# A change to a kernel

A Trainium2 kernel in Tile for eight cores. Each change is traced through the code before it is run; then its result is given, and at the end why.

## The reference

~~~python
import numpy as np
import jax
import jax.numpy as jnp
def _softmax(x, axis=-1):
    return jax.nn.softmax(x, axis=axis)
def _gelu(x):
    return jax.nn.gelu(x, approximate=True)
def _silu(x):
    return jax.nn.silu(x)
def _sigmoid(x):
    return jax.nn.sigmoid(x)
def _layernorm(x, axis=-1, eps=1e-05):
    m = jnp.mean(x, axis=axis, keepdims=True)
    v = jnp.var(x, axis=axis, keepdims=True)
    return (x - m) / jnp.sqrt(v + eps)
def _scatter_add(tgt, idx, src, axis=0):
    return tgt.at[idx].add(src)
def _segment_sum(src, seg, n):
    return jax.ops.segment_sum(src, seg, n)
kernel_name = 'mk_seq_postln_d1_jaxref_r4_151869'
def setup_float32(seed: int=0):
    np.random.seed(seed)
    _w = jnp.asarray
    def _L0_attn_setup():
        import jax, jax.numpy as jnp
        import numpy as np
        D = 512
        HQ = 16
        HKV = 4
        HEAD_DIM = D // HQ
        REP = HQ // HKV
        key = jax.random.key(0)
        kx, kq, kk, kv, ko = jax.random.split(key, 5)
        B, S = (2, 512)
        scale = 1.0 / np.sqrt(D)
        return {'x': jax.random.normal(kx, (B, S, D), dtype=jnp.float32), 'Wq': jax.random.normal(kq, (D, HQ * HEAD_DIM), dtype=jnp.float32) * scale, 'Wk': jax.random.normal(kk, (D, HKV * HEAD_DIM), dtype=jnp.float32) * scale, 'Wv': jax.random.normal(kv, (D, HKV * HEAD_DIM), dtype=jnp.float32) * scale, 'Wo': jax.random.normal(ko, (D, D), dtype=jnp.float32) * scale}
    _L0_attn_in = _L0_attn_setup()
    def _L0_ffn_setup():
        import jax, jax.numpy as jnp
        import numpy as np
        QMAX = 127.0
        QMIN = -128.0
        key = jax.random.key(0)
        k1, k2, k3 = jax.random.split(key, 3)
        B, N, D, O = (4, 1024, 512, 512)
        x = jax.random.normal(k1, (B, N, D), dtype=jnp.float32)
        weight = jax.random.normal(k2, (O, D), dtype=jnp.float32)
        bias = jax.random.normal(k3, (O,), dtype=jnp.float32)
        return {'x': x, 'weight': weight, 'bias': bias}
    _L0_ffn_in = _L0_ffn_setup()
    _d = {'L0_attn_x': _L0_attn_in['x'], 'L0_attn_Wq': _L0_attn_in['Wq'], 'L0_attn_Wk': _L0_attn_in['Wk'], 'L0_attn_Wv': _L0_attn_in['Wv'], 'L0_attn_Wo': _L0_attn_in['Wo'], 'L0_ffn_weight': _L0_ffn_in['weight'], 'L0_ffn_bias': _L0_ffn_in['bias']}
    _x0 = _d['L0_attn_x']
    _d['L0_attn_x'] = jax.random.normal(jax.random.fold_in(jax.random.key(0), 1), (8, 512, 512), dtype=_x0.dtype)
    del _x0
    return _d
def reference_float32(L0_attn_x, L0_attn_Wq, L0_attn_Wk, L0_attn_Wv, L0_attn_Wo, L0_ffn_weight, L0_ffn_bias):
    def _L0_attn_ref(x, Wq, Wk, Wv, Wo):
        import jax, jax.numpy as jnp
        import numpy as np
        D = 512
        HQ = 16
        HKV = 4
        HEAD_DIM = D // HQ
        REP = HQ // HKV
        B, S, _ = x.shape
        q = (x @ Wq).reshape(B, S, HQ, HEAD_DIM).transpose(0, 2, 1, 3)
        k = (x @ Wk).reshape(B, S, HKV, HEAD_DIM).transpose(0, 2, 1, 3)
        v = (x @ Wv).reshape(B, S, HKV, HEAD_DIM).transpose(0, 2, 1, 3)
        k = jnp.repeat(k, REP, axis=1)
        v = jnp.repeat(v, REP, axis=1)
        scores = jnp.einsum('bhqd,bhkd->bhqk', q, k) / jnp.sqrt(jnp.asarray(HEAD_DIM, dtype=x.dtype))
        attn = jax.nn.softmax(scores, axis=-1)
        out = jnp.einsum('bhqk,bhkd->bhqd', attn, v)
        out = out.transpose(0, 2, 1, 3).reshape(B, S, HQ * HEAD_DIM)
        return out @ Wo
    def _L0_ffn_ref(x, weight, bias):
        import jax, jax.numpy as jnp
        import numpy as np
        QMAX = 127.0
        QMIN = -128.0
        w_max = jnp.clip(jnp.max(jnp.abs(weight), axis=1, keepdims=True), 1e-08, None)
        w_scale = w_max / QMAX
        w_q = jnp.clip(jnp.round(weight / w_scale), QMIN, QMAX).astype(jnp.int8)
        w_scale = w_scale.squeeze(1).astype(jnp.float32)
        x_max = jnp.max(jnp.abs(x), axis=2, keepdims=True)
        x_scale = jnp.maximum(x_max / QMAX, 1e-12)
        x_q = jnp.clip(jnp.round(x / x_scale), QMIN, QMAX).astype(jnp.int8)
        acc = jnp.einsum('bnd,od->bno', x_q.astype(jnp.int32), w_q.astype(jnp.int32))
        y = acc.astype(jnp.float32) * x_scale.astype(jnp.float32) * w_scale[None, None, :]
        y = y + bias
        return y.astype(x.dtype)
    x = L0_attn_x
    x = _layernorm(x + _L0_attn_ref(x, L0_attn_Wq, L0_attn_Wk, L0_attn_Wv, L0_attn_Wo), axis=-1)
    x = _layernorm(x + _L0_ffn_ref(x, L0_ffn_weight, L0_ffn_bias), axis=-1)
    return x
_drawn_inputs = setup_float32
def setup_float32(seed=0):
    import zlib
    import numpy as np
    out = dict(_drawn_inputs(seed))
    spreads = {}
    factors = {}
    for name, (base, spread) in spreads.items():
        noise = np.random.default_rng([zlib.crc32(name.encode()), seed]).standard_normal(out[name].shape)
        drawn = base * np.exp(spread * noise) if base else spread * noise
        out[name] = jnp.asarray(drawn.astype(out[name].dtype))
    for name, factor in factors.items():
        out[name] = (out[name] * factor).astype(out[name].dtype)
    return out
def setup_inputs():
    return {k: jnp.asarray(v).astype(jnp.bfloat16) for k, v in setup_float32(0).items()}
def reference(**inputs):
    out = reference_float32(**{k: v.astype(jnp.float32) for k, v in inputs.items()})
    return jax.tree.map(lambda v: v.astype(jnp.bfloat16), out)
~~~

## The kernel

This version passes the check below.

~~~python
import concourse.bass as bass
from concourse import mybir
from concourse.masks import make_identity
from concourse.libnrt import PhysicalAddress, get_dma_mask_from_physical, logical_to_physical_core_id
BF = mybir.dt.bfloat16
F16 = mybir.dt.float16
F32 = mybir.dt.float32
ALU = mybir.AluOpType
ACTF = mybir.ActivationFunctionType
AX = mybir.AxisListType
POOL = mybir.EngineType.Pool
SP = mybir.EngineType.SP
S = 512
D = 512
P = 128
G = 4
T = 4
HD = 32
NCH = 4
MAGIC = 1536.0
SCALE = 1.0 / (32.0 ** 0.5)
def input_shard_spec():
    return {"L0_attn_x": (("core_a", "core_b", "hbm"), None, None)}
def kernel(tc, ins, outs):
    nc = tc.nc
    x = ins["L0_attn_x"]
    wq, wk, wv, wo = (ins["L0_attn_W" + n] for n in "qkvo")
    wf, bias = ins["L0_ffn_weight"], ins["L0_ffn_bias"]
    out = outs[0]
    with (
        tc.sbuf_pool(name="const", bufs=1) as cp,
        tc.sbuf_pool(name="work", bufs=2) as wp,
        tc.sbuf_pool(name="pp", bufs=2) as ppool,
        tc.psum_pool(name="scps", bufs=2) as scp,
        tc.psum_pool(name="ops", bufs=2) as op_,
        tc.psum_pool(name="mmps", bufs=2) as mp,
    ):
        x_sb = cp.tile([P, NCH, D], BF, name="x_sb")
        wq_sb = cp.tile([P, 4, G, T, HD], BF, name="wq_sb")
        wk_sb = cp.tile([P, 4, P], BF, name="wk_sb")
        wv_sb = cp.tile([P, 4, P], BF, name="wv_sb")
        wo_sb = cp.tile([P, 4, D], BF, name="wo_sb")
        wf_sb = cp.tile([P, 4, D], BF, name="wf_sb")
        bias_sb = cp.tile([P, D], BF, name="bias_sb")
        xr = x[0].rearrange("(c p) d -> p c d", p=P)
        wqr = wq.rearrange("(c p) n -> p c n", p=P)
        for c in range(NCH):
            nc.sync.dma_start(out=x_sb[:, c, :], in_=xr[:, c, :])
        for h in range(2):
            nc.scalar.dma_start(
                out=wq_sb[:, 2 * h:2 * h + 2].rearrange("p c g t d -> p c (g t d)"),
                in_=wqr[:, 2 * h:2 * h + 2, :],
            )
        nc.scalar.dma_start(out=wk_sb[:], in_=wk.rearrange("(c p) n -> p c n", p=P))
        nc.sync.dma_start(out=wv_sb[:], in_=wv.rearrange("(c p) n -> p c n", p=P))
        nc.sync.dma_start(
            out=bias_sb[:], in_=bias.rearrange("(o n) -> o n", o=1).broadcast_to([P, D])
        )
        nc.sync.dma_start(out=wf_sb[:], in_=wf.rearrange("(c p) n -> p c n", p=P))
        nc.sync.dma_start(out=wo_sb[:], in_=wo.rearrange("(c p) n -> p c n", p=P))
        zer = cp.tile([P, D], BF, name="zer")
        nc.vector.memset(zer[:], 0.0)
        ident = cp.tile([P, P], BF, name="ident")
        make_identity(nc, ident[:])
        ident16 = cp.tile([P, P], F16, name="ident16")
        nc.vector.tensor_copy(ident16[:], ident[:])
        va = cp.tile([P, 4, G, HD + 1], BF, name="va")
        nc.gpsimd.memset(va[:], 1.0)
        mhalf = cp.tile([P, 1], F32, name="mhalf")
        nc.vector.memset(mhalf[:], -0.5)
        tbl = cp.tile([P, 1], F32, name="tbl")
        nc.scalar.activation(tbl[:], zer[:, 0:1], ACTF.Exp)
        wps = mp.tile([P, D], F32, name="wps", tag="mm")
        for i in range(8):
            nc.tensor.matmul(wps[:], zer[:, 0:P], zer[:], start=True, stop=True)
        xT = cp.tile([P, 4, S], BF, name="xT")
        def x_transpose(c):
            tp = scp.tile([P, 4, P], BF, name="tp", tag="sc")
            for dc in range(4):
                nc.tensor.transpose(tp[:, dc, :], x_sb[:, c, dc * P:(dc + 1) * P], ident[:])
            nc.vector.tensor_copy(xT[:, 0:2, c * P:(c + 1) * P], tp[:, 0:2])
            nc.scalar.copy(xT[:, 2:4, c * P:(c + 1) * P], tp[:, 2:4])
        kT = cp.tile([P, S], BF, name="kT")
        def make_k(h):
            kps = op_.tile([P, 256], F32, name="kps", tag="ops")
            sl = slice(h * 256, (h + 1) * 256)
            for dc in range(4):
                nc.tensor.matmul(kps[:], wk_sb[:, dc, :], xT[:, dc, sl], start=dc == 0, stop=dc == 3)
            (nc.scalar.copy if h == 0 else nc.vector.tensor_copy)(kT[:, sl], kps[:])
        wqp = cp.tile([P, 4, T, G, HD], BF, name="wqp")
        q = cp.tile([P, NCH, T, P], BF, name="q")
        def make_q(c):
            qps = mp.tile([P, T, P], F32, name="qps", tag="mm")
            for t in range(T):
                for dc in range(4):
                    nc.tensor.matmul(
                        qps[:, t, :],
                        wqp[:, dc, t].rearrange("p g d -> p (g d)"),
                        xT[:, dc, c * P:(c + 1) * P],
                        start=dc == 0,
                        stop=dc == 3,
                    )
            nc.vector.tensor_copy(q[:, c], qps[:])
        def make_v():
            vps = mp.tile([P, 4, P], F32, name="vps", tag="mm")
            for tt in range(4):
                for dc in range(4):
                    nc.tensor.matmul(
                        vps[:, tt, :],
                        xT[:, dc, tt * P:(tt + 1) * P],
                        wv_sb[:, dc, :],
                        start=dc == 0,
                        stop=dc == 3,
                    )
            nc.vector.tensor_copy(
                va[:, :, :, 0:HD], vps[:].rearrange("p k (g d) -> p k g d", g=G)
            )
        x_transpose(0)
        for dc in range(4):
            nc.vector.tensor_copy(wqp[:, dc], wq_sb[:, dc].rearrange("p g t d -> p t g d"))
        x_transpose(1)
        make_q(0)
        make_k(0)
        x_transpose(2)
        x_transpose(3)
        make_k(1)
        wT = cp.tile([P, 4, D], BF, name="wT")
        def prep_w():
            wmx = cp.tile([P, 4], F32, name="wmx")
            wsc = cp.tile([P, 4], F32, name="wsc")
            wiv = cp.tile([P, 4], F32, name="wiv")
            for oc in range(4):
                nc.vector.tensor_reduce(
                    wmx[:, oc:oc + 1], wf_sb[:, oc, :], axis=AX.X, op=ALU.max, apply_absolute_value=True
                )
            nc.vector.tensor_scalar(wsc[:], wmx[:], 1e-8, 1.0 / 127.0, op0=ALU.max, op1=ALU.mult)
            nc.vector.reciprocal(wiv[:], wsc[:])
            for oc in range(4):
                t1 = wp.tile([P, D], F16, name="wt1")
                nc.gpsimd.tensor_scalar(
                    t1[:], wf_sb[:, oc, :], wiv[:, oc:oc + 1], MAGIC, op0=ALU.mult, op1=ALU.add
                )
                t2 = wp.tile([P, D], BF, name="wt2")
                nc.gpsimd.tensor_scalar(
                    t2[:], t1[:], -MAGIC, wsc[:, oc:oc + 1], op0=ALU.add, op1=ALU.mult
                )
                tp = mp.tile([P, 4, P], BF, name="wtp", tag="mm")
                for dc in range(4):
                    nc.tensor.transpose(tp[:, dc, :], t2[:, dc * P:(dc + 1) * P], ident[:])
                nc.vector.tensor_copy(wT[:, :, oc * P:(oc + 1) * P], tp[:])
        every = cp.tile([P, NCH, 8, D], BF, name="every")
        fin = [cp.tile([P, D], BF, name=f"fin{c}") for c in range(NCH)]
        def attn(c):
            pt = ppool.tile([P, 2, 4, 2, T, P], BF, name="pt")
            o_sb = wp.tile([P, 2, 8, HD], BF, name="o_sb")
            for i in range(2):
                ops = op_.tile([P, 8, HD + 1], F32, name="ops", tag="ops")
                for kt in range(4):
                    sc = scp.tile([P, 2, 512], F32, name="sc", tag="sc")
                    for j in range(2):
                        gs = slice((2 * i + j) * HD, (2 * i + j + 1) * HD)
                        nc.tensor.matmul(
                            sc[:, j, :],
                            kT[gs, kt * P:(kt + 1) * P],
                            q[gs, c].rearrange("p t q -> p (t q)"),
                            start=True,
                            stop=True,
                        )
                    nc.scalar.activation(
                        pt[:, i, kt].rearrange("p j t q -> p j (t q)"),
                        sc[:],
                        ACTF.Exp,
                        scale=SCALE,
                    )
                if c == 0 and i == 0:
                    make_v()
                for j in range(2):
                    for t in range(T):
                        for kt in range(4):
                            nc.tensor.matmul(
                                ops[:, j * T + t, :],
                                pt[:, i, kt, j, t, :],
                                va[:, kt, 2 * i + j, :],
                                start=kt == 0,
                                stop=kt == 3,
                            )
                ri = wp.tile([P, 8, 1], F32, name=f"ri{i}")
                nc.vector.reciprocal(ri[:], ops[:, :, HD:HD + 1])
                nc.vector.tensor_tensor(
                    o_sb[:, i], ops[:, :, 0:HD], ri[:].broadcast_to([P, 8, HD]), op=ALU.mult
                )
            return o_sb
        def rstd_of(mv, nm):
            ve = wp.tile([P, 1], F32, name=nm + "ve")
            nc.vector.tensor_scalar_add(ve[:], mv[:, 1:2], 1e-5)
            rs = wp.tile([P, 1], F32, name=nm + "rs")
            nc.gpsimd.tensor_tensor(rs[:], ve[:], mhalf[:], op=ALU.pow)
            return rs
        def post(c, o_sb, last):
            otp = mp.tile([P, 4, P], BF, name="otp", tag="mm")
            of = o_sb[:].rearrange("p b h d -> p (b h d)")
            for fc in range(4):
                nc.tensor.transpose(otp[:, fc, :], of[:, fc * P:(fc + 1) * P], ident[:])
            oT = wp.tile([P, 4, P], BF, name="oT")
            nc.vector.tensor_copy(oT[:], otp[:])
            aps = mp.tile([P, D], F32, name="aps", tag="mm")
            nc.tensor.matmul(aps[:], ident[:], x_sb[:, c, :], start=True, stop=False)
            for fc in range(4):
                nc.tensor.matmul(aps[:], oT[:, fc, :], wo_sb[:, fc, :], start=False, stop=fc == 3)
            st = wp.tile([P, 6], F32, name="st")
            nc.vector.bn_stats(st[:], aps[:])
            mv = wp.tile([P, 2], F32, name="mv")
            nc.vector.bn_aggr(mv[:], st[:])
            rs = rstd_of(mv, "a")
            x1 = wp.tile([P, D], F32, name="x1")
            nc.vector.tensor_scalar(
                x1[:], aps[:], mv[:, 0:1], rs[:], op0=ALU.subtract, op1=ALU.mult
            )
            am = wp.tile([P, 1], F32, name="am")
            nc.vector.tensor_reduce(am[:], x1[:], axis=AX.X, op=ALU.max, apply_absolute_value=True)
            xs = wp.tile([P, 1], F32, name="xs")
            nc.vector.tensor_scalar(xs[:], am[:], 1.0 / 127.0, 1e-12, op0=ALU.mult, op1=ALU.max)
            xi = wp.tile([P, 1], F32, name="xi")
            nc.vector.reciprocal(xi[:], xs[:])
            xq = wp.tile([P, D], F16, name="xq")
            (nc.vector if last else nc.gpsimd).tensor_scalar(
                xq[:], x1[:], xi[:], MAGIC, op0=ALU.mult, op1=ALU.add
            )
            x1b = wp.tile([P, D], F32, name="x1b")
            nc.gpsimd.tensor_tensor(x1b[:], x1[:], bias_sb[:], op=ALU.add)
            qtp = mp.tile([P, 4, P], F16, name="qtp", tag="mm")
            for dc in range(4):
                nc.tensor.transpose(qtp[:, dc, :], xq[:, dc * P:(dc + 1) * P], ident16[:])
            xqT = wp.tile([P, 4, P], BF, name="xqT")
            nc.vector.tensor_scalar(xqT[:], qtp[:], -MAGIC, 127.0, op0=ALU.add, op1=ALU.min)
            fps = mp.tile([P, D], F32, name="fps", tag="mm")
            for dc in range(4):
                nc.tensor.matmul(fps[:], xqT[:, dc, :], wT[:, dc, :], start=dc == 0, stop=dc == 3)
            z = wp.tile([P, D], F32, name="z")
            nc.vector.scalar_tensor_tensor(
                z[:], fps[:], xs[:], x1b[:], op0=ALU.mult, op1=ALU.add
            )
            st2 = wp.tile([P, 6], F32, name="st2")
            nc.vector.bn_stats(st2[:], z[:])
            mv2 = wp.tile([P, 2], F32, name="mv2")
            nc.vector.bn_aggr(mv2[:], st2[:])
            rs2 = rstd_of(mv2, "b")
            (nc.vector if last else nc.gpsimd).tensor_scalar(
                fin[c][:], z[:], mv2[:, 0:1], rs2[:], op0=ALU.subtract, op1=ALU.mult
            )
        o = {}
        o[0] = attn(0)
        for c in range(1, NCH):
            make_q(c)
        prep_w()
        for c in range(NCH):
            if c + 1 < NCH:
                o[c + 1] = attn(c + 1)
            post(c, o[c], c == NCH - 1)
        outr = out.rearrange("b (c p) d -> p b c d", p=P)
        with tc.collective(
            replica_groups=[list(range(8))], shared_outs=[every[:]], sems=NCH
        ) as cc:
            cc.wait_entry_barrier(synchronizes=[every[:]])
            for c in range(NCH):
                for arm in tc.SwitchCoreId([POOL, SP], n=128):
                    me = arm.logical % 8
                    base = arm.logical - me
                    if me != 0:
                        dst = logical_to_physical_core_id(base, arm.node_id_4)
                        dpa = PhysicalAddress.from_phys(dst)
                        mask = get_dma_mask_from_physical(arm.pa.phys, dst)
                        cc.remote_dma(
                            every[:, c, me, :],
                            fin[c][:],
                            remote_sem=cc.sems[c],
                            pid=dpa.pnc,
                            routing_id=dpa.rid,
                            dma_engine_mask=mask,
                        )
                    else:
                        tot = 0
                        for r in range(1, 8):
                            src = logical_to_physical_core_id(base + r, arm.node_id_4)
                            tot += bin(get_dma_mask_from_physical(src, arm.pa.phys)).count("1")
                        cc.wait_inc(cc.sems[c], tot, acquire=[every[:, c]])
                        nc.sync.dma_start(out=outr[:, 0, c, :], in_=fin[c][:])
                        nc.sync.dma_start(out=outr[:, 1:8, c, :], in_=every[:, c, 1:8, :])
~~~

## The check

Each version is built for the chip and then run in the instruction-level simulator with its race detector on. The run must end, and the outputs must be finite and agree with the reference within bounds. A version can fail by a data race, a semaphore race, a deadlock, NaN or inf, wrong values, a read of memory that it has not written, or a refusal by the build. The simulator fills memory that was never written with NaN and refuses most reads of bytes that still belong to an earlier tile. Tile gives a tile its slot at its first write; tiles of one tag take their slots in the order in which the code first writes them, while other ready work may be reordered; a deadlock over slots is found when the kernel is built.

## Change 1, to the kernel above

~~~diff
--- before.py
+++ after.py
@@ -31,9 +31,7 @@
         tc.sbuf_pool(name="const", bufs=1) as cp,
         tc.sbuf_pool(name="work", bufs=2) as wp,
         tc.sbuf_pool(name="pp", bufs=2) as ppool,
-        tc.psum_pool(name="scps", bufs=2) as scp,
-        tc.psum_pool(name="ops", bufs=2) as op_,
-        tc.psum_pool(name="mmps", bufs=2) as mp,
+        tc.psum_pool(name="ps", bufs=1) as psp,
     ):
         x_sb = cp.tile([P, NCH, D], BF, name="x_sb")
         wq_sb = cp.tile([P, 4, G, T, HD], BF, name="wq_sb")
@@ -42,221 +40,330 @@
         wo_sb = cp.tile([P, 4, D], BF, name="wo_sb")
         wf_sb = cp.tile([P, 4, D], BF, name="wf_sb")
         bias_sb = cp.tile([P, D], BF, name="bias_sb")
-        xr = x[0].rearrange("(c p) d -> p c d", p=P)
-        wqr = wq.rearrange("(c p) n -> p c n", p=P)
-        for c in range(NCH):
-            nc.sync.dma_start(out=x_sb[:, c, :], in_=xr[:, c, :])
-        for h in range(2):
-            nc.scalar.dma_start(
-                out=wq_sb[:, 2 * h:2 * h + 2].rearrange("p c g t d -> p c (g t d)"),
-                in_=wqr[:, 2 * h:2 * h + 2, :],
-            )
-        nc.scalar.dma_start(out=wk_sb[:], in_=wk.rearrange("(c p) n -> p c n", p=P))
-        nc.sync.dma_start(out=wv_sb[:], in_=wv.rearrange("(c p) n -> p c n", p=P))
-        nc.sync.dma_start(
-            out=bias_sb[:], in_=bias.rearrange("(o n) -> o n", o=1).broadcast_to([P, D])
-        )
-        nc.sync.dma_start(out=wf_sb[:], in_=wf.rearrange("(c p) n -> p c n", p=P))
-        nc.sync.dma_start(out=wo_sb[:], in_=wo.rearrange("(c p) n -> p c n", p=P))
         zer = cp.tile([P, D], BF, name="zer")
-        nc.vector.memset(zer[:], 0.0)
+        mhalf = cp.tile([P, 1], F32, name="mhalf")
+        tbl = cp.tile([P, 1], F32, name="tbl")
         ident = cp.tile([P, P], BF, name="ident")
-        make_identity(nc, ident[:])
         ident16 = cp.tile([P, P], F16, name="ident16")
-        nc.vector.tensor_copy(ident16[:], ident[:])
         va = cp.tile([P, 4, G, HD + 1], BF, name="va")
-        nc.gpsimd.memset(va[:], 1.0)
-        mhalf = cp.tile([P, 1], F32, name="mhalf")
-        nc.vector.memset(mhalf[:], -0.5)
-        tbl = cp.tile([P, 1], F32, name="tbl")
-        nc.scalar.activation(tbl[:], zer[:, 0:1], ACTF.Exp)
-        wps = mp.tile([P, D], F32, name="wps", tag="mm")
-        for i in range(8):
-            nc.tensor.matmul(wps[:], zer[:, 0:P], zer[:], start=True, stop=True)
         xT = cp.tile([P, 4, S], BF, name="xT")
-        def x_transpose(c):
-            tp = scp.tile([P, 4, P], BF, name="tp", tag="sc")
-            for dc in range(4):
-                nc.tensor.transpose(tp[:, dc, :], x_sb[:, c, dc * P:(dc + 1) * P], ident[:])
-            nc.vector.tensor_copy(xT[:, 0:2, c * P:(c + 1) * P], tp[:, 0:2])
-            nc.scalar.copy(xT[:, 2:4, c * P:(c + 1) * P], tp[:, 2:4])
         kT = cp.tile([P, S], BF, name="kT")
-        def make_k(h):
-            kps = op_.tile([P, 256], F32, name="kps", tag="ops")
+        kX = cp.tile([P, S], BF, name="kX")
+        wqp = cp.tile([P, 4, T, G, HD], BF, name="wqp")
+        qs = [cp.tile([P, T, P], BF, name=f"q{c}") for c in range(NCH)]
+        qx = [cp.tile([P, T, P], BF, name=f"qx{c}") for c in range(NCH)]
+        wT = cp.tile([P, 4, D], BF, name="wT")
+        every = cp.tile([P, NCH, 8, D], BF, name="every")
+        fin = [cp.tile([P, D], BF, name=f"fin{c}") for c in range(NCH)]
+        V, A, PE, GP = nc.vector, nc.scalar, nc.tensor, nc.gpsimd
+        ring = [0]
+        def ring_tile(shape, dt, name):
+            t = psp.tile(shape, dt, name=name, tag=f"s{ring[0] % 3}")
+            ring[0] += 1
+            return t
+        def loads():
+            xr = x[0].rearrange("(c p) d -> p c d", p=P)
+            wqr = wq.rearrange("(c p) n -> p c n", p=P)
+            for c in range(NCH):
+                nc.sync.dma_start(out=x_sb[:, c, :], in_=xr[:, c, :])
+            for h in range(2):
+                A.dma_start(
+                    out=wq_sb[:, 2 * h:2 * h + 2].rearrange("p c g t d -> p c (g t d)"),
+                    in_=wqr[:, 2 * h:2 * h + 2, :],
+                )
+            A.dma_start(out=wk_sb[:], in_=wk.rearrange("(c p) n -> p c n", p=P))
+            nc.sync.dma_start(out=wv_sb[:], in_=wv.rearrange("(c p) n -> p c n", p=P))
+            nc.sync.dma_start(out=wf_sb[:], in_=wf.rearrange("(c p) n -> p c n", p=P))
+            nc.sync.dma_start(out=wo_sb[:], in_=wo.rearrange("(c p) n -> p c n", p=P))
+            nc.sync.dma_start(
+                out=bias_sb[:], in_=bias.rearrange("(o n) -> o n", o=1).broadcast_to([P, D])
+            )
+        def x_transpose(c, tag):
+            tp = psp.tile([P, 4, P], BF, name="tp", tag=tag)
+            for dc in range(4):
+                PE.transpose(tp[:, dc, :], x_sb[:, c, dc * P:(dc + 1) * P], ident[:])
+            sl = slice(c * P, (c + 1) * P)
+            A.copy(xT[:, 2:4, sl], tp[:, 2:4])
+            V.tensor_copy(xT[:, 0:2, sl], tp[:, 0:2])
+        def k_mm(ps, h):
             sl = slice(h * 256, (h + 1) * 256)
             for dc in range(4):
-                nc.tensor.matmul(kps[:], wk_sb[:, dc, :], xT[:, dc, sl], start=dc == 0, stop=dc == 3)
-            (nc.scalar.copy if h == 0 else nc.vector.tensor_copy)(kT[:, sl], kps[:])
-        wqp = cp.tile([P, 4, T, G, HD], BF, name="wqp")
-        q = cp.tile([P, NCH, T, P], BF, name="q")
-        def make_q(c):
-            qps = mp.tile([P, T, P], F32, name="qps", tag="mm")
-            for t in range(T):
+                PE.matmul(ps, wk_sb[:, dc, :], xT[:, dc, sl], start=dc == 0, stop=dc == 3)
+        def q_mm(ps, c, ts=range(T)):
+            for t in ts:
                 for dc in range(4):
-                    nc.tensor.matmul(
-                        qps[:, t, :],
+                    PE.matmul(
+                        ps[:, t * P:(t + 1) * P],
                         wqp[:, dc, t].rearrange("p g d -> p (g d)"),
                         xT[:, dc, c * P:(c + 1) * P],
                         start=dc == 0,
                         stop=dc == 3,
                     )
-            nc.vector.tensor_copy(q[:, c], qps[:])
-        def make_v():
-            vps = mp.tile([P, 4, P], F32, name="vps", tag="mm")
+        def q_ev(ps, c):
+            V.tensor_copy(qs[c][:].rearrange("p t q -> p (t q)"), ps)
+        def swap(dst, src):
+            nc.sync.dma_start(out=dst[0:64], in_=src[64:128])
+            nc.sync.dma_start(out=dst[64:128], in_=src[0:64])
+        def v_mm(ps):
             for tt in range(4):
                 for dc in range(4):
-                    nc.tensor.matmul(
-                        vps[:, tt, :],
+                    PE.matmul(
+                        ps[:, tt * P:(tt + 1) * P],
                         xT[:, dc, tt * P:(tt + 1) * P],
                         wv_sb[:, dc, :],
                         start=dc == 0,
                         stop=dc == 3,
                     )
-            nc.vector.tensor_copy(
-                va[:, :, :, 0:HD], vps[:].rearrange("p k (g d) -> p k g d", g=G)
-            )
-        x_transpose(0)
-        for dc in range(4):
-            nc.vector.tensor_copy(wqp[:, dc], wq_sb[:, dc].rearrange("p g t d -> p t g d"))
-        x_transpose(1)
-        make_q(0)
-        make_k(0)
-        x_transpose(2)
-        x_transpose(3)
-        make_k(1)
-        wT = cp.tile([P, 4, D], BF, name="wT")
-        def prep_w():
-            wmx = cp.tile([P, 4], F32, name="wmx")
-            wsc = cp.tile([P, 4], F32, name="wsc")
-            wiv = cp.tile([P, 4], F32, name="wiv")
-            for oc in range(4):
-                nc.vector.tensor_reduce(
-                    wmx[:, oc:oc + 1], wf_sb[:, oc, :], axis=AX.X, op=ALU.max, apply_absolute_value=True
-                )
-            nc.vector.tensor_scalar(wsc[:], wmx[:], 1e-8, 1.0 / 127.0, op0=ALU.max, op1=ALU.mult)
-            nc.vector.reciprocal(wiv[:], wsc[:])
+        wmx = cp.tile([P, 4], F32, name="wmx")
+        wsc = cp.tile([P, 4], F32, name="wsc")
+        wiv = cp.tile([P, 4], F32, name="wiv")
+        wt2 = [None] * 4
+        def w_max(oc):
+            V.tensor_reduce(
+                wmx[:, oc:oc + 1], wf_sb[:, oc, :], axis=AX.X, op=ALU.max, apply_absolute_value=True
+            )
+        def w_quant():
+            V.tensor_scalar(wsc[:], wmx[:], 1e-8, 1.0 / 127.0, op0=ALU.max, op1=ALU.mult)
+            V.reciprocal(wiv[:], wsc[:])
             for oc in range(4):
                 t1 = wp.tile([P, D], F16, name="wt1")
-                nc.gpsimd.tensor_scalar(
+                GP.tensor_scalar(
                     t1[:], wf_sb[:, oc, :], wiv[:, oc:oc + 1], MAGIC, op0=ALU.mult, op1=ALU.add
                 )
-                t2 = wp.tile([P, D], BF, name="wt2")
-                nc.gpsimd.tensor_scalar(
-                    t2[:], t1[:], -MAGIC, wsc[:, oc:oc + 1], op0=ALU.add, op1=ALU.mult
-                )
-                tp = mp.tile([P, 4, P], BF, name="wtp", tag="mm")
-                for dc in range(4):
-                    nc.tensor.transpose(tp[:, dc, :], t2[:, dc * P:(dc + 1) * P], ident[:])
-                nc.vector.tensor_copy(wT[:, :, oc * P:(oc + 1) * P], tp[:])
-        every = cp.tile([P, NCH, 8, D], BF, name="every")
-        fin = [cp.tile([P, D], BF, name=f"fin{c}") for c in range(NCH)]
-        def attn(c):
-            pt = ppool.tile([P, 2, 4, 2, T, P], BF, name="pt")
-            o_sb = wp.tile([P, 2, 8, HD], BF, name="o_sb")
-            for i in range(2):
-                ops = op_.tile([P, 8, HD + 1], F32, name="ops", tag="ops")
-                for kt in range(4):
-                    sc = scp.tile([P, 2, 512], F32, name="sc", tag="sc")
-                    for j in range(2):
-                        gs = slice((2 * i + j) * HD, (2 * i + j + 1) * HD)
-                        nc.tensor.matmul(
-                            sc[:, j, :],
-                            kT[gs, kt * P:(kt + 1) * P],
-                            q[gs, c].rearrange("p t q -> p (t q)"),
-                            start=True,
-                            stop=True,
-                        )
-                    nc.scalar.activation(
-                        pt[:, i, kt].rearrange("p j t q -> p j (t q)"),
-                        sc[:],
-                        ACTF.Exp,
-                        scale=SCALE,
+                wt2[oc] = cp.tile([P, D], BF, name=f"wt2{oc}")
+                GP.tensor_scalar(
+                    wt2[oc][:], t1[:], -MAGIC, wsc[:, oc:oc + 1], op0=ALU.add, op1=ALU.mult
+                )
+        def w_tr(oc, tag):
+            tp = psp.tile([P, 4, P], BF, name="wtp", tag=tag)
+            for dc in range(4):
+                PE.transpose(tp[:, dc, :], wt2[oc][:, dc * P:(dc + 1) * P], ident[:])
+            V.tensor_copy(wT[:, :, oc * P:(oc + 1) * P], tp[:])
+        pts = {}
+        def pt_of(n):
+            c, i, kt = n // 8, n % 8 // 4, n % 4
+            if n % 4 == 0:
+                pts[c, i] = ppool.tile([P, 4, 2, T, P], BF, name=f"pt{i}")
+            return pts[c, i][:, kt]
+        def scores(n, k=1):
+            tiles = [ring_tile([P, 2, 512], F32, "sc") for _ in range(k)]
+            for j in range(2):
+                for e in range(k):
+                    c, i, kt = (n + e) // 8, (n + e) % 8 // 4, (n + e) % 4
+                    if e == 0:
+                        kk, qq, st = kT, qs[c], 2 * i + j
+                    else:
+                        kk, qq, st = kX, qx[c], (2 * i + j + 2) % 4
+                    gs = slice(st * HD, (st + 1) * HD)
+                    PE.matmul(
+                        tiles[e][:, j, :],
+                        kk[gs, kt * P:(kt + 1) * P],
+                        qq[gs].rearrange("p t q -> p (t q)"),
+                        start=True,
+                        stop=True,
                     )
-                if c == 0 and i == 0:
-                    make_v()
-                for j in range(2):
-                    for t in range(T):
-                        for kt in range(4):
-                            nc.tensor.matmul(
-                                ops[:, j * T + t, :],
-                                pt[:, i, kt, j, t, :],
-                                va[:, kt, 2 * i + j, :],
-                                start=kt == 0,
-                                stop=kt == 3,
-                            )
+            for e in range(k):
+                A.activation(
+                    pt_of(n + e).rearrange("p j t q -> p j (t q)"), tiles[e][:], ACTF.Exp, scale=SCALE
+                )
+        osb, opst = {}, {}
+        def pv(n):
+            c, i, kt = n // 8, n % 8 // 4, n % 4
+            if kt == 0:
+                opst[c, i] = psp.tile([P, 8, HD + 1], F32, name="ops", tag="ops")
+            ops = opst[c, i]
+            for j in range(2):
+                for t in range(T):
+                    PE.matmul(
+                        ops[:, j * T + t, :],
+                        pts[c, i][:, kt, j, t, :],
+                        va[:, kt, 2 * i + j, :],
+                        start=kt == 0,
+                        stop=kt == 3,
+                        skip_group_check=True,
+                    )
+            if kt == 3:
+                if i == 0:
+                    osb[c] = wp.tile([P, 2, 8, HD], BF, name="o_sb")
                 ri = wp.tile([P, 8, 1], F32, name=f"ri{i}")
-                nc.vector.reciprocal(ri[:], ops[:, :, HD:HD + 1])
-                nc.vector.tensor_tensor(
-                    o_sb[:, i], ops[:, :, 0:HD], ri[:].broadcast_to([P, 8, HD]), op=ALU.mult
-                )
-            return o_sb
+                V.reciprocal(ri[:], ops[:, :, HD:HD + 1])
+                V.tensor_tensor(
+                    osb[c][:, i], ops[:, :, 0:HD], ri[:].broadcast_to([P, 8, HD]), op=ALU.mult
+                )
         def rstd_of(mv, nm):
             ve = wp.tile([P, 1], F32, name=nm + "ve")
-            nc.vector.tensor_scalar_add(ve[:], mv[:, 1:2], 1e-5)
+            V.tensor_scalar_add(ve[:], mv[:, 1:2], 1e-5)
             rs = wp.tile([P, 1], F32, name=nm + "rs")
-            nc.gpsimd.tensor_tensor(rs[:], ve[:], mhalf[:], op=ALU.pow)
+            GP.tensor_tensor(rs[:], ve[:], mhalf[:], op=ALU.pow)
             return rs
-        def post(c, o_sb, last):
-            otp = mp.tile([P, 4, P], BF, name="otp", tag="mm")
-            of = o_sb[:].rearrange("p b h d -> p (b h d)")
+        R = {}
+        def post_a(c, tag="mm"):
+            otp = psp.tile([P, 4, P], BF, name="otp", tag=tag)
+            of = osb[c][:].rearrange("p b h d -> p (b h d)")
             for fc in range(4):
-                nc.tensor.transpose(otp[:, fc, :], of[:, fc * P:(fc + 1) * P], ident[:])
+                PE.transpose(otp[:, fc, :], of[:, fc * P:(fc + 1) * P], ident[:])
             oT = wp.tile([P, 4, P], BF, name="oT")
-            nc.vector.tensor_copy(oT[:], otp[:])
-            aps = mp.tile([P, D], F32, name="aps", tag="mm")
-            nc.tensor.matmul(aps[:], ident[:], x_sb[:, c, :], start=True, stop=False)
+            V.tensor_copy(oT[:], otp[:])
+            R[c, "oT"] = oT
+        def post_b1(c, tag="mm"):
+            aps = psp.tile([P, D], F32, name="aps", tag=tag)
             for fc in range(4):
-                nc.tensor.matmul(aps[:], oT[:, fc, :], wo_sb[:, fc, :], start=False, stop=fc == 3)
+                PE.matmul(aps[:], R[c, "oT"][:, fc, :], wo_sb[:, fc, :], start=fc == 0, stop=fc == 3)
+            y = wp.tile([P, D], F32, name="y")
+            V.tensor_tensor(y[:], aps[:], x_sb[:, c, :], op=ALU.add)
             st = wp.tile([P, 6], F32, name="st")
-            nc.vector.bn_stats(st[:], aps[:])
+            V.bn_stats(st[:], y[:])
             mv = wp.tile([P, 2], F32, name="mv")
-            nc.vector.bn_aggr(mv[:], st[:])
-            rs = rstd_of(mv, "a")
+            V.bn_aggr(mv[:], st[:])
+            R[c, "b"] = y, mv, rstd_of(mv, "a")
+        def post_b2(c, last):
+            y, mv, rs = R[c, "b"]
             x1 = wp.tile([P, D], F32, name="x1")
-            nc.vector.tensor_scalar(
-                x1[:], aps[:], mv[:, 0:1], rs[:], op0=ALU.subtract, op1=ALU.mult
-            )
+            V.tensor_scalar(x1[:], y[:], mv[:, 0:1], rs[:], op0=ALU.subtract, op1=ALU.mult)
             am = wp.tile([P, 1], F32, name="am")
-            nc.vector.tensor_reduce(am[:], x1[:], axis=AX.X, op=ALU.max, apply_absolute_value=True)
+            V.tensor_reduce(am[:], x1[:], axis=AX.X, op=ALU.max, apply_absolute_value=True)
             xs = wp.tile([P, 1], F32, name="xs")
-            nc.vector.tensor_scalar(xs[:], am[:], 1.0 / 127.0, 1e-12, op0=ALU.mult, op1=ALU.max)
+            V.tensor_scalar(xs[:], am[:], 1.0 / 127.0, 1e-12, op0=ALU.mult, op1=ALU.max)
             xi = wp.tile([P, 1], F32, name="xi")
-            nc.vector.reciprocal(xi[:], xs[:])
+            V.reciprocal(xi[:], xs[:])
             xq = wp.tile([P, D], F16, name="xq")
-            (nc.vector if last else nc.gpsimd).tensor_scalar(
+            (V if last else GP).tensor_scalar(
                 xq[:], x1[:], xi[:], MAGIC, op0=ALU.mult, op1=ALU.add
             )
             x1b = wp.tile([P, D], F32, name="x1b")
-            nc.gpsimd.tensor_tensor(x1b[:], x1[:], bias_sb[:], op=ALU.add)
-            qtp = mp.tile([P, 4, P], F16, name="qtp", tag="mm")
-            for dc in range(4):
-                nc.tensor.transpose(qtp[:, dc, :], xq[:, dc * P:(dc + 1) * P], ident16[:])
+            GP.tensor_tensor(x1b[:], x1[:], bias_sb[:], op=ALU.add)
+            R[c, "c"] = xq, xs, x1b
+        def post_c(c, tag="mm"):
+            xq, xs, x1b = R[c, "c"]
+            qtp = psp.tile([P, 4, P], F16, name="qtp", tag=tag)
+            for dc in range(4):
+                PE.transpose(qtp[:, dc, :], xq[:, dc * P:(dc + 1) * P], ident16[:])
             xqT = wp.tile([P, 4, P], BF, name="xqT")
-            nc.vector.tensor_scalar(xqT[:], qtp[:], -MAGIC, 127.0, op0=ALU.add, op1=ALU.min)
-            fps = mp.tile([P, D], F32, name="fps", tag="mm")
-            for dc in range(4):
-                nc.tensor.matmul(fps[:], xqT[:, dc, :], wT[:, dc, :], start=dc == 0, stop=dc == 3)
+            V.tensor_scalar(xqT[:], qtp[:], -MAGIC, 127.0, op0=ALU.add, op1=ALU.min)
+            R[c, "xqT"] = xqT
+        def post_d1(c, tag="mm"):
+            xq, xs, x1b = R[c, "c"]
+            xqT = R[c, "xqT"]
+            fps = psp.tile([P, D], F32, name="fps", tag=tag)
+            for dc in range(4):
+                PE.matmul(fps[:], xqT[:, dc, :], wT[:, dc, :], start=dc == 0, stop=dc == 3)
             z = wp.tile([P, D], F32, name="z")
-            nc.vector.scalar_tensor_tensor(
-                z[:], fps[:], xs[:], x1b[:], op0=ALU.mult, op1=ALU.add
-            )
+            V.scalar_tensor_tensor(z[:], fps[:], xs[:], x1b[:], op0=ALU.mult, op1=ALU.add)
+            R[c, "z"] = z
+        def post_d2(c, last):
+            z = R[c, "z"]
             st2 = wp.tile([P, 6], F32, name="st2")
-            nc.vector.bn_stats(st2[:], z[:])
+            V.bn_stats(st2[:], z[:])
             mv2 = wp.tile([P, 2], F32, name="mv2")
-            nc.vector.bn_aggr(mv2[:], st2[:])
+            V.bn_aggr(mv2[:], st2[:])
             rs2 = rstd_of(mv2, "b")
-            (nc.vector if last else nc.gpsimd).tensor_scalar(
+            (V if last else GP).tensor_scalar(
                 fin[c][:], z[:], mv2[:, 0:1], rs2[:], op0=ALU.subtract, op1=ALU.mult
             )
-        o = {}
-        o[0] = attn(0)
-        for c in range(1, NCH):
-            make_q(c)
-        prep_w()
-        for c in range(NCH):
-            if c + 1 < NCH:
-                o[c + 1] = attn(c + 1)
-            post(c, o[c], c == NCH - 1)
+        V.memset(zer[:], 0.0)
+        V.memset(mhalf[:], -0.5)
+        make_identity(nc, ident[:])
+        GP.tensor_copy(ident16[:], ident[:])
+        GP.memset(va[:], 1.0)
+        with tc.manual_schedule(
+            engines={mybir.EngineType.PE, mybir.EngineType.Activation, mybir.EngineType.DVE}
+        ):
+            loads()
+            A.activation(tbl[:], zer[:, 0:1], ACTF.Exp)
+            wps = psp.tile([P, D], F32, name="wps", tag="s2")
+            for i in range(5):
+                PE.matmul(wps[:], zer[:, 0:P], zer[:], start=True, stop=True)
+            x_transpose(0, "mm")
+            for dc in range(2):
+                V.tensor_copy(wqp[:, dc], wq_sb[:, dc].rearrange("p g t d -> p t g d"))
+            x_transpose(1, "ops")
+            for dc in range(2, 4):
+                V.tensor_copy(wqp[:, dc], wq_sb[:, dc].rearrange("p g t d -> p t g d"))
+            qk = ring_tile([P, 2, 512], F32, "qk")
+            q_mm(qk[:, 0], 0)
+            V.tensor_copy(qs[0][:, 0:2].rearrange("p t q -> p (t q)"), qk[:, 0, 0:256])
+            x_transpose(2, "mm")
+            k_mm(qk[:, 1, 0:256], 0)
+            A.copy(qs[0][:, 2:4].rearrange("p t q -> p (t q)"), qk[:, 0, 256:512])
+            V.tensor_copy(kT[:, 0:256], qk[:, 1, 0:256])
+            x_transpose(3, "ops")
+            scores(0)
+            k1 = psp.tile([P, 256], F32, name="k1", tag="mm")
+            k_mm(k1[:], 1)
+            V.tensor_copy(kT[:, 256:512], k1[:])
+            swap(kX, kT)
+            scores(1)
+            xa = ring_tile([P, 2, 512], F32, "xa")
+            v_mm(xa[:, 1])
+            V.tensor_copy(
+                va[:, :, :, 0:HD], xa[:, 1].rearrange("p (k g d) -> p k g d", g=G, d=HD)
+            )
+            scores(2)
+            q_mm(xa[:, 0], 1)
+            q_ev(xa[:, 0], 1)
+            swap(qx[1], qs[1])
+            pv(0)
+            scores(3)
+            pv(1)
+            xb = ring_tile([P, 2, 512], F32, "xb")
+            q_mm(xb[:, 0], 2, (0, 1))
+            w_max(0)
+            scores(4)
+            pv(2)
+            q_mm(xb[:, 0], 2, (2, 3))
+            q_ev(xb[:, 0], 2)
+            swap(qx[2], qs[2])
+            scores(5)
+            pv(3)
+            q_mm(xb[:, 1], 3, (0, 1))
+            w_max(1)
+            w_max(2)
+            ring[0] += 1
+            scores(6)
+            pv(4)
+            q_mm(xb[:, 1], 3, (2, 3))
+            q_ev(xb[:, 1], 3)
+            swap(qx[3], qs[3])
+            scores(7)
+            pv(5)
+            w_max(3)
+            w_quant()
+            for c in range(1, NCH):
+                for m in range(4):
+                    n = 8 * c + 2 * m
+                    if c == 1 and m == 0:
+                        scores(n, 2)
+                        pv(n - 2)
+                    if n + 2 < 8 * NCH:
+                        scores(n + 2, 2)
+                    pv(n - 1)
+                    if c == 1:
+                        w_tr(m, "mm")
+                    if m == 1:
+                        if c >= 2:
+                            post_c(c - 2)
+                        post_a(c - 1)
+                    elif m == 2:
+                        post_b1(c - 1)
+                    elif m == 3:
+                        if c >= 2:
+                            post_d1(c - 2)
+                        post_b2(c - 1, False)
+                        if c >= 2:
+                            post_d2(c - 2, False)
+                    pv(n)
+            n = NCH * 8 - 1
+            pv(n)
+            L = NCH - 1
+            post_a(L, "s0")
+            post_c(L - 1, "s2")
+            post_b1(L, "s1")
+            post_d1(L - 1, "s2")
+            post_b2(L, True)
+            post_d2(L - 1, False)
+            post_c(L, "s0")
+            post_d1(L, "s1")
+            post_d2(L, True)
         outr = out.rearrange("b (c p) d -> p b c d", p=P)
         with tc.collective(
             replica_groups=[list(range(8))], shared_outs=[every[:]], sems=NCH
~~~

### Trace

1. The diff, in order.
 - Pools: `scps`, `ops`, `mmps` (2 bufs each) become one `ps` pool, bufs=1, with tags `s0`, `s1`, `s2`, `mm`, `ops`.
 - Tiles are hoisted; `q` splits into `qs[c]`; `kX` and `qx[c]` are new; `wt2{oc}` become const tiles.
 - `loads`, `x_transpose`, `k_mm`, `q_mm`, `v_mm` are recut; `swap` adds DMAs.
 - `scores(n, k)` issues one or two score tiles; `pt` becomes `pt0`/`pt1`.
 - `pv(n)` does one key tile for eight outputs, with `skip_group_check=True`.
 - `post` becomes `post_a` to `post_d2`; the residual moves from PE to VectorE.
 - The body runs in `tc.manual_schedule` for PE, Activation and DVE. The collective is unaltered.

2. PSUM space. `[P, 2, 512]` F32 is 4096 bytes, two banks; three ring tags take six. `mm` holds at most 512 F32, one bank. `ops` is 8*33*4 = 1056 bytes, one bank. The total is 8 of 8 banks, so it fits.

3. Does any ring tag get rewritten before its previous tile is finished in program order? `wps` takes s2. Then qk=s0, scores(0)=s1, scores(1)=s2, xa=s0, scores(2)=s1, scores(3)=s2, xb=s0, scores(4)=s1, scores(5)=s2. `ring[0] += 1` skips s0 while `xb` is live, so scores(6)=s1 and scores(7)=s2. `scores(8, 2)` takes s0 and s1, after `q_ev(xb[:, 1], 3)`. `xa` has its last read in `q_ev(xa[:, 0], 1)`, before `xb`. In the steady part each pair rotates: (10,11) on s2,s0; (12,13) on s1,s2; the last pair (30,31) on s1,s2. Each earlier tile's `A.activation` precedes its successor's matmul. The tail tiles on s0, s1, s2 follow all scores. No cycle here.

4. `mm` and `ops`. `mm` goes x_transpose(0), x_transpose(2), k1, then `w_tr` and post tiles, each evacuated before the next is first written. `ops` goes x_transpose(1), x_transpose(3), then the `pv` tiles. The `pv` order is 0 to 5, then 6, 7, 8 in trip c=1 m=0, then 9, 10, and so on to 29, 30, and finally 31. Each kt==0 call follows the kt==3 call with its two VectorE reads. In-order engines meet no backward wait; deadlock closes.

5. SBUF rotation. `pt0` and `pt1` have two 8192-byte slots each; pt(2,0) is first written at `scores(16, 2)`, long after `pv(3)` last reads pt(0,0). `post_b2(0)` writes `xq`, `xs`, `x1b`; `post_c(0)` and `post_d1(0)` read them before `post_b2(2)` needs the same slots. `osb[0]` is finished at `pv(7)`, before `post_a(0)` at c=1 m=1.

6. Do the swapped operands hold the right heads? `dst[0:64], in_=src[64:128]` and its partner move row group s to (s+2)%4. The score code for e=1 uses `(2 * i + j + 2) % 4` on both `kX` and `qx[c]`, so operands match. `kX` is filled after both halves of `kT`; `qx[1]` is filled after `q_ev(xa[:, 0], 1)` and first read at `scores(8, 2)`. `qx[0]` is never read, since k=1 for c=0. Each read has a DMA writer.

7. Could the two row tiles collide in PSUM? For n=8, j=0 the matmuls use row groups 0 and 2 and write `tiles[0][:, 0]` and `tiles[1][:, 0]`; j=1 uses groups 1 and 3 and the other halves. These are four different banks. The Trainium skill's PSUM page makes collisions between row tiles a per-bank matter, so nothing collides.

8. Shared `qk` and `xb`. VectorE and ScalarE both read bank 0 of `qk`, in one tile; Tile serialises same-bank accesses by different engines. `k_mm` uses bank 1. `q_mm(xb[:, 0], 2, (0, 1))` finishes two groups before (2, 3) opens new ones, so their clears of bits leave finished data intact. The same holds for `v_mm`: dc is the inner loop, and no group there is open when another starts.

9. New operands. `V.tensor_tensor(y[:], aps[:], x_sb[:, c, :])` has one PSUM input, which is allowed. `GP.tensor_copy(ident16, ident)` is SBUF only. The unmasked fp16 rounding path keeps `MAGIC`. `va` gets its ones from `GP.memset` before the `xa[:, 1]` copy fills columns 0 to 31, and `pv(0)` follows.

10. Does `pv` keep its sums? Formerly `for kt in range(4)` was innermost: each of the eight column groups closed before the next opened. Now kt is fixed per call, the loops are j and t, and the flags are `start=kt == 0`, `stop=kt == 3`. All eight outputs `ops[:, j * T + t, :]` lie in one 2 KiB bank and all four quadrants.

11. By hand for `pv(0)`. Region 0 (columns 0 to 32) starts: the bits are cleared, data is written, its bits are set. Region 1 (33 to 65) starts: the whole bank's bits are cleared, region 0's included, then region 1's are set. After region 7 only columns 231 to 263 have bits set; the data of regions 0 to 6 remains but their bits are clear.
 The Trainium skill, on the partial sum buffer, says that a starting matmul clears bits across the whole bank of the quadrants written, and that an open group whose bits another start cleared overwrites at its next matmul, without an error.

12. `pv(1)`, kt=1, start False. Regions 0 to 6 have clear bits, so each is overwritten by its kt=1 product, and its bits are set. Region 7 adds. `pv(2)` and `pv(3)` add everywhere. Final sums: regions 0 to 6 hold kt=1..3 only; region 7 holds all four. This repeats for every (c, i), regardless of timing, because PE keeps issue order.

13. Does a group check stop it? `skip_group_check=True` is passed on these very matmuls; by its name it turns a group check off. Its body is not printed. The flag does not change `start`.

14. Is the result finite and is the loss large enough? Column 32 of `va` is one, so the denominator loses the same 128 keys: the ratio is a valid softmax over keys 128 to 511, hence no NaN. For seven of eight heads a quarter of the keys is missing. With scores of spread near 1, about 512/e = 188 keys count effectively, against 141 after the loss; the attention output shifts by about sqrt(1/141 - 1/188) = 0.05 in units of v's spread, near 60 % of its own size 0.07. After the residual and both layer norms this is an error of roughly 4 to 5 % of the output's spread, with peaks several times that. The bounds are not printed, but bf16 rounding is far smaller.

15. Remaining places. The collective still sends `fin[c]`, written by `post_d2(c, ...)` for c=0..3: c=0 and 1 in the loop, 2 and 3 in the tail. Its waits are unaltered.

16. Forecast. Space, slot order, swapped heads and row tiles all close. One fault stands and is certain on every schedule: interleaved groups in the `ops` bank, each with its own start, lose the first key tile of seven regions in eight. The run should finish with finite numbers that disagree. The residual doubt is whether the unseen bound admits a 4 to 5 % error.

Verdict before the run: it gives wrong values (chance of passing: 9 in 100).

### Result

The version gave wrong values.

~~~text
AssertionError: relative error 3.964850e-02 > 2e-2
assert 0.03964850327228633 < 0.02
~~~

## Trying a fix

Steps 10 to 12 found this fault. The error 3.964850e-02 against the bound 2e-2 fits step 14's estimate for the lost kt=0 products. A repair must clear the `ops` bank once per tile; `v_mm`, `q_mm` and `k_mm` close each group before the next opens.

~~~diff
--- before.py
+++ after.py
@@ -179,5 +179,5 @@
                         pts[c, i][:, kt, j, t, :],
                         va[:, kt, 2 * i + j, :],
-                        start=kt == 0,
+                        start=kt == 0 and j == 0 and t == 0,
                         stop=kt == 3,
                         skip_group_check=True,
~~~

The first matmul of each `ops` tile clears the bank in all four quadrants. The other seven kt=0 matmuls find clear bits on their disjoint columns and overwrite; kt=1 to 3 then add everywhere. Issue order on PE is fixed. Tile order, space and slots are unchanged. The remaining risk is a smaller numerical fault that the lost products hid, which the trace gives little reason to expect. Chance of passing: 93 in 100.

The patched version passed the check.

The run confirms that this one flag was all that kept the version from the bound; it was not run on a chip. The patch cures the fault and gives up nothing: the kt-by-kt order of `pv` stays. No other place needs it. One phrase is too strong, "must clear the `ops` bank once per tile": closing each group before the next opens, or on trn2 zeros by VectorE with no start flag, would serve too.

## Why change 1 failed

The Trainium skill's PSUM page decides the case: a starting matmul clears the written-bits of the whole 2 KiB bank on the quadrants it writes, so groups open together there may carry one start between them, on the first matmul issued, and need disjoint columns. Before the change kt was innermost, and each group finished before the next start. On a chip the harm is the same: that page measured this overwrite on trn2, with no error raised.

The trace in hindsight. The forecast was right. Steps 10 to 12 decided it, and 7*33 = 231, so the surviving region is columns 231 to 263 as stated.

Step 14's estimate of "roughly 4 to 5 %" rested on an assumed score spread and lies slightly above what was measured; its open doubt about the bound is settled by the message. Its square root is wrong: sqrt(1/141 - 1/188) is 0.042, not 0.05, and 0.042 is what agrees with "near 60 %" of 0.07. Step 13 guessed from a name what `skip_group_check=True` does; the run reached its numeric comparison, so no group check stopped it. Steps 2 to 9 are borne out only in that the patched version, otherwise identical, passes in the simulator.

To carry over. When a change moves the accumulation loop outside the loop over outputs that share a PSUM bank and quadrant, check that no start flag comes while another group there is still open: with disjoint columns, only the first matmul issued there may carry it, or, on trn2, none does and VectorE zeroes the region first.
